# A change to a kernel

A Trainium2 kernel in raw Bass. Each change is traced through the code before it is run; then its result is given, and at the end why.

## The inputs

From the reference program:

~~~python
kernel_name = 'mk_sandwich_d1_jaxref_r8_ff4c01'
_drawn_inputs = setup_inputs
def setup_inputs(seed: int=0):
    np.random.seed(seed)
    _w = jnp.asarray
    def _L0_attn_setup():
        import jax, jax.numpy as jnp
        import numpy as np
        B, S, EMB = (2, 256, 512)
        NHEADS, KVHEADS, HEAD_D = (32, 8, 128)
        SPLITS = (NHEADS * HEAD_D, KVHEADS * HEAD_D, KVHEADS * HEAD_D)
        key = jax.random.key(seed)
        k1, k2, k3 = jax.random.split(key, 3)
        q = jax.random.normal(k1, (B, S, EMB), dtype=jnp.float32)
        w_qkv = jax.random.normal(k2, (sum(SPLITS), EMB), dtype=jnp.float32) * 0.02
        w_dense = jax.random.normal(k3, (EMB, NHEADS * HEAD_D), dtype=jnp.float32) * 0.02
        return {'q': q, 'w_qkv': w_qkv, 'w_dense': w_dense}
    _L0_attn_in = _L0_attn_setup()
    def _L0_ffn_setup():
        import jax, jax.numpy as jnp
        import numpy as np
        BS = 128
        FP8_MAX = 448.0
        def act_quant(x):
            T, K = x.shape
            xb = x.reshape(T, K // BS, BS)
            amax = jnp.max(jnp.abs(xb), axis=-1)
            scale = amax / FP8_MAX + 1e-12
            xq = (xb / scale[:, :, None]).reshape(T, K)
            return (xq, scale)
        def linear_dsv3(x, wq, w_scale):
            T, K = x.shape
            N = wq.shape[0]
            xq, xs = act_quant(x)
            xdq = (xq.reshape(T, K // BS, BS) * xs[:, :, None]).reshape(T, K)
            wdq = (wq.reshape(N // BS, BS, K // BS, BS) * w_scale[:, None, :, None]).reshape(N, K)
            return xdq @ wdq.T
        key = jax.random.key(seed)
        ks = jax.random.split(key, 4)
        DIM, INTER = (512, 1792)
        def make_qweight(k, n, m):
            w = jax.random.normal(k, (n, m), dtype=jnp.float32) * 0.02
            wb = w.reshape(n // BS, BS, m // BS, BS)
            amax = jnp.max(jnp.abs(wb), axis=(1, 3))
            scale = amax / FP8_MAX + 1e-12
            wq = (wb / scale[:, None, :, None]).reshape(n, m)
            return (wq, scale)
        x = jax.random.normal(ks[0], (2, 128, DIM), dtype=jnp.float32)
        w1, w1_scale = make_qweight(ks[1], INTER, DIM)
        w3, w3_scale = make_qweight(ks[2], INTER, DIM)
        w2, w2_scale = make_qweight(ks[3], DIM, INTER)
        return {'x': x, 'w1': w1, 'w1_scale': w1_scale, 'w3': w3, 'w3_scale': w3_scale, 'w2': w2, 'w2_scale': w2_scale}
    _L0_ffn_in = _L0_ffn_setup()
    _d = {'L0_attn_q': _L0_attn_in['q'], 'L0_attn_w_qkv': _L0_attn_in['w_qkv'], 'L0_attn_w_dense': _L0_attn_in['w_dense'], 'L0_ffn_w1': _L0_ffn_in['w1'], 'L0_ffn_w1_scale': _L0_ffn_in['w1_scale'], 'L0_ffn_w3': _L0_ffn_in['w3'], 'L0_ffn_w3_scale': _L0_ffn_in['w3_scale'], 'L0_ffn_w2': _L0_ffn_in['w2'], 'L0_ffn_w2_scale': _L0_ffn_in['w2_scale']}
    _x0 = _d['L0_attn_q']
    _d['L0_attn_q'] = jax.random.normal(jax.random.fold_in(jax.random.key(seed), 1), (1, 1024, 512), dtype=_x0.dtype)
    del _x0
    return _d
def setup_inputs(seed=0):
    import zlib
    import numpy as np
    out = dict(_drawn_inputs(seed))
    spreads = {}
    factors = {}
    for name, (base, spread) in spreads.items():
        noise = np.random.default_rng([zlib.crc32(name.encode()), seed]).standard_normal(out[name].shape)
        drawn = base * np.exp(spread * noise) if base else spread * noise
        out[name] = jnp.asarray(drawn.astype(out[name].dtype))
    for name, factor in factors.items():
        out[name] = (out[name] * factor).astype(out[name].dtype)
    return out
~~~

## The kernel

This version passes the check below. Parts that the changes do not touch are left out, as marked.

~~~python
from contextlib import ExitStack
import concourse.bass as bass
from concourse import mybir
F32 = mybir.dt.float32
F32R = mybir.dt.float32r
ALU = mybir.AluOpType
ACT = mybir.ActivationFunctionType
AXX = mybir.AxisListType.X
P = 128
BANK = 512
KB = 1024
NEG = -1.0e38
# ... lines 13 to 15 left out
def sandwich_kernel(nc, x, w_v, w_qk, w_dense, w_up, w_down, s_up, s_down, out):
    S, D = x.shape
    G, HG = w_dense.shape[0], w_dense.shape[2]
    KT = D // P
    NT = S // P
# ... lines 21 to 24 left out
    TPB = BANK // P
    T = G * NT
# ... lines 27 to 30 left out
    ORDER = [t for a in range(NT // 2) for t in (NT // 2 - 1 - a, NT - 1 - a)]
    LAST = ORDER[:NT - 2] + [ORDER[NT - 1], ORDER[NT - 2]]
    TILES = ORDER * (G - 1) + LAST
# ... lines 34 to 42 left out
    VALUES = ([(i, 0) for i in range(NT)] + [(i, 1) for i in range(NT // 2, NT)] + [(i, 1) for i in range(NT // 2)])
    def p_banks(t):
        return (TILES[t] + TPB) // TPB
# ... lines 46 to 52 stand in the diff
        s, g, items, following, two = t % NT, t // NT, [], t < T - 1, p_banks(t) == 2
        last = g == G - 1
        if t == 0:
            shares = [[], [], [], []]
        elif not two:
            shares = [[], [0], [1], [2, 3]]
        else:
            shares = [[], [0], [1], []] if following else [[], [0, 1], [], [2]]
        exps = [("E", t + 1, h) for h in range(HG) if following and not swapped(t + 1, h)]
        for h in range(HG):
            items.append(("P", t, 0, h))
            if following and not swapped(t + 1, h):
                items.append(("S", t + 1, h))
            if h >= 1:
                items += exps[:1]
# ... lines 68 to 71 left out
            if t == 1 and h == 0:
                items.append(("RQ", 3))
            if h == 2 and T - NT <= t < T - 2:
                items.append(("RQ", t + 2))
            if not last and s in (4, 5) and h % 2:
# ... lines 77 to 83 stand in the diff
                          ("P", t, 1, 2), ("PV", t, 0), ("P", t, 1, 3), ("PV", t, 1)]
            else:
                items += [("P", t, 1, 0), ("Y", t - 1, 3), ("P", t, 1, 1), ("P", t, 1, 2), ("PV", t, 0), ("PV", t, 1),
                          ("P", t, 1, 3)]
        items += exps if not two else []
        if t >= 1:
            items.append(("A", t - 1))
        if t == T - NT:
            items.append(("zeros",))
        if t == 0:
            items.append(("mask",))
        if last:
            if not following:
                items.append(("X", 0))
        elif s in (4, 6):
            items.append(("D", g + 1, (s - 4) // 2))
        items += [("PV", t, j) for j in range(2 if two else 0, TILES[t] + 1)]
        items.append(("O", t))
        return items
# ... lines 103 to 123 stand in the diff
        ATTENTION += pair_items(t - 2)
    ATTENTION += [("PV", T - NT - 1, j) for j in range(TILES[T - NT - 1] + 1)] + [("O", T - NT - 1)]
    ATTENTION += [item for t in range(T - NT, T) for item in step_items(t)]
# ... lines 127 to 169 stand in the diff
    SOFT = {item: k for k, item in enumerate([(0, u) for u in range(HG)] + [item[1:] for item in ATTENTION if item[0] == "S"])}
    assert list(SOFT)[HG:] == [item[1:] for item in ATTENTION if item[0] == "E"]
    LAST_SCORE = [max(SOFT[t, u] for u in range(HG)) for t in range(T)]
    ACT_NORMS = {("P", 59, 1, 3): [("square_y", 0), ("norm_y", 0)], ("P", 60, 0, 0): [("square_x1", 0), ("square_y", 1)],
                 ("E", 61, 2): [("square_y", 2)], ("E", 62, 2): [("norm_y", 1)],
# ... lines 175 to 206 left out
    def keys_of(t, u):
        return (TILES[t] + 1) * P if swapped(t, u) else TILES[t] * P + SPAN * (u + 1)
    def swap_count(t, h):
        return SWAPPED.index(t) + 1
    def score_offset(n):
        return max(0, 2 * P - (n - BANK)) if n > BANK else 0
    with ExitStack() as ctx:
        base = -(-nc.sbuf_base // 64) * 64
        def at(name, kb, shape, dt=F32):
            return nc.alloc_sbuf_tensor_at(name, shape, dt, offset=base + int(kb * KB))
        def sem(name):
            return ctx.enter_context(nc.semaphore(name))
        PARTS = ("hi", "lo")
# ... lines 220 to 231 left out
        pT = [at(f"pT_{p}", 16 * n, [P, NT, BANK], F32R) for n, p in enumerate(PARTS)]
        pT_short = [at(f"pT_short_{p}", 162 + 8 * n, [P, TPB, BANK], F32R) for n, p in enumerate(PARTS)]
        wd = [[at(f"wd{e}_{p}", (182, 32)[e] + 8 * n, [P, HG, D], F32R) for n, p in enumerate(PARTS)] for e in range(2)]
        v = [[at(f"v{e}_{p}", (206, 48)[e] + 4 * n, [P, NT, P], F32R) for n, p in enumerate(PARTS)] for e in range(2)]
        probs_short = at("probs_short", 56, [P, HG, BANK])
# ... lines 237 to 245 stand in the diff
        y = at("y", 84, [P, NT, D])
        qT = [[at(f"qT{e}_{p}", 150 + 4 * e + 2 * n, [P, HG * P], F32R) for n, p in enumerate(PARTS)] for e in range(3)]
        q_raw = [at(f"q_raw{e}", 178 + 2 * e, [P, HG * P]) for e in range(2)]
        raw_wd = at("raw_wd", 134, [P, HG, D])
        xn1T = [at(f"xn1T_{p}", 100 + 16 * n, [P, KT, S], F32R) for n, p in enumerate(PARTS)]
# ... lines 251 to 266 left out
        mask = small("mask", [P, S])
# ... lines 268 to 279 left out
        g_sb = mask[:, 0:2 * CW].rearrange("p (s c) -> p s c", s=2)
        h_sb = mask[:, 2 * CW:4 * CW].rearrange("p (s c) -> p s c", s=2)
# ... lines 282 to 288 stand in the diff
        psO, psY = psOY[:, 0, :], psOY[:, 1, :]
        quad_bank = [psT[:, 0, :], psT[:, 1, :], psO, psY]
        x_in = [sem(f"x_in{i}") for i in range(NT)]
        scales_in = sem("scales_in")
        wv0_in = [sem(f"wv0_in{k}") for k in range(KT)]
        wv1_in = sem("wv1_in")
        raw_in = [sem(f"raw_in{e}") for e in range(2)]
        v_out = [sem(f"v_out{e}") for e in range(3)]
# ... lines 297 to 303 stand in the diff
        pool_passed, dve_passed, pool_step, ffn_step = (sem(n) for n in ("pool_passed", "dve_passed", "pool_step",
                                                                         "ffn_step"))
        wv_hi, wv_lo_pool, wv_lo_dve = sem("wv_hi"), sem("wv_lo_pool"), sem("wv_lo_dve")
        stat_x, rstd_x, offset_x, xn_ready = (sem(n) for n in ("stat_x", "rstd_x", "offset_x", "xn_ready"))
        x_full, x_hi, x_lo, x32_ready = (sem(n) for n in ("x_full", "x_hi", "x_lo", "x32_ready"))
        vu_full, vu_done = sem("vu_full"), sem("vu_done")
        tsum_ready, tf_hi, tf_lo = sem("tsum_ready"), sem("tf_hi"), sem("tf_lo")
        ssum_ready, wa_hi, wa_lo, ws_hi, ws_lo = (sem(n) for n in ("ssum_ready", "wa_hi", "wa_lo", "ws_hi", "ws_lo"))
        p_full, w_done, a_done = sem("p_full"), sem("w_done"), sem("a_done")
        q_hi, q_lo, kv_hi, kv_lo = (sem(n) for n in ("q_hi", "q_lo", "kv_hi", "kv_lo"))
        wd_ready = sem("wd_ready")
        stat_fin, rstd_fin = sem("stat_fin"), sem("rstd_fin")
        mean_y, var_y, rstd_y, off_y, yn_ready = (sem(n) for n in ("mean_y", "var_y", "rstd_y", "off_y", "yn_ready"))
        mean_x, x1_ready, var_x1, rstd_x1, off_x1, x1n_ready = (sem(n) for n in ("mean_x", "x1_ready", "var_x1", "rstd_x1",
                                                                                "off_x1", "x1n_ready"))
        own_step, xn1_ready = sem("own_step"), sem("xn1_ready")
        t_full, t_hi, t_done = sem("t_full"), sem("t_hi"), sem("t_done")
        s_full, s_done, e_done, r_done, p_ready = (sem(n) for n in ("s_full", "s_done", "e_done", "r_done", "p_ready"))
        o_full, o_hi, o_done, y_full, y_done = (sem(n) for n in ("o_full", "o_hi", "o_done", "y_full", "y_done"))
        scaled, up_ready, down_ready = sem("scaled"), sem("up_ready"), sem("down_ready")
        gu_full, g_done, h_made, h_step, h_scaled, h_ready = (sem(n) for n in ("gu_full", "g_done", "h_made", "h_step",
                                                                              "h_scaled", "h_ready"))
        ht_full, ht_hi, ht_done, d_full, d_done = (sem(n) for n in ("ht_full", "ht_hi", "ht_done", "d_full", "d_done"))
        z_ready, fin_ready, last_ready = sem("z_ready"), sem("fin_ready"), sem("last_ready")
# ... lines 328 to 330 left out
        def x_rows(t, i):
            first = 2 * B11 if i < NT // 2 else 2 * T4
# ... lines 333 to 337 left out
        def from_units(tile):
            return tile[:].rearrange("p (u b q) -> p b u q", u=HG, b=HG)
        def by_head(tile):
            return tile[:].rearrange("p (b u q) -> p b u q", u=HG, b=HG)
        def pT_of(t):
            return pT_short if t + 1 in SWAPPED else pT
        def turned(item):
            _, t, b, h = item
            return [u[:, b * TPB:min((b + 1) * TPB, TILES[t] + 1), h * P:(h + 1) * P] for u in pT_of(t)]
        def whole_row(t, u):
            if swapped(t, u):
                return probs_long[:, u, 0:keys_of(t, u)]
            buffer, n = (probs_mid, mid) if t == T - 2 else (probs_long, S) if TILES[t] >= TPB else (probs_short, BANK)
            return buffer[:, u, n - (TILES[t] + 1) * P:n]
        def column(t, u):
            return slice(SOFT[t, u] % (2 * HG), SOFT[t, u] % (2 * HG) + 1)
        def swap_number(t, u):
# ... lines 355 to 365 stand in the diff
        def _(sp):
            def load_x(i):
                sp.dma_start(xt[:, i, :], x[i * P:(i + 1) * P, :]).then_inc(x_in[i], 16)
            def load_kv(g):
                e = g % 2
                sp.dma_start(kT[e][1][:].bitcast(F32), k_scr[g]).then_inc(kv_in[e], 16)
# ... lines 372 to 394 stand in the diff
                if n >= 2:
                    sp.wait_ge(wa_lo, 3 * (n - 1))
# ... lines 397 to 442 left out
            sp.wait_ge(outA, 16 * QUADS)
            sp.wait_ge(outB, 16 * QUADS)
# ... lines 445 to 454 stand in the diff
                    if g >= 1:
                        sp.wait_ge(o_full, g * NT)
# ... lines 457 to 479 left out
        def _(pool):
# ... lines 481 to 484 left out
            def low(dst, source, hi):
                return nc.gpsimd.tensor_tensor(dst, source, hi.bitcast(F32), ALU.subtract)
            def values_weight(f, k):
                pool.wait_ge(wv_hi, f * KT + k + 1)
                cols = slice(f * BANK, (f + 1) * BANK)
                low(wv[1][:, k, cols], raw[f][:, k, :], wv[0][:, k, cols]).then_inc(wv_lo_pool, 1)
# ... lines 491 to 506 left out
            def weight_blocks(n):
                for k, (block_, f, e) in enumerate(((A11, 0, 0), (A12, 0, 1), (A22, 1, 1))):
                    pool.wait_ge(wa_hi, 3 * n + k + 1)
                    low(wf[n % 2][1][:, block_], raw[n % 2][:, 2 * e:2 * e + 2, f * 2 * P:(f + 1) * 2 * P],
                        wf[n % 2][0][:, block_]).then_inc(wa_lo, 1)
            def restore_kv(g, piece):
                pool.wait_ge(kv_hi, g * PIECES_KV + piece + 1)
                hi, lo = restored(g % 2, piece)
# ... lines 515 to 522 stand in the diff
                    if g >= 2:
                        pool.wait_ge(y_full, (g - 1) * NT)
                hi, lo = (t[:, h, :] for t in wd[g % 2])
                nc.gpsimd.tensor_scalar(hi, raw_wd[:, h, :], 1.0, 1.0, ALU.mult, ALU.mult).then_inc(pool_step, 1)
                pool.wait_ge(pool_step, g * HG + h + 1)
                low(lo, raw_wd[:, h, :], hi).then_inc(wd_ready, 1)
            def norm_head(t, h):
                pool.wait_ge(r_done, softmax_count(t, h))
                row = whole_row(t, h)[:, 0:keys_of(t, h)]
                nc.gpsimd.tensor_scalar(row, row, rsum[:, column(t, h)], 1.0, ALU.mult, ALU.mult).then_inc(p_ready, 1)
            def wait_apart():
                pool.sem_inc(pool_passed, 1)
            def prepare(c, slot, k):
# ... lines 536 to 544 left out
                nc.gpsimd.tensor_tensor(blocks, blocks, scales, ALU.mult).then_inc(ffn_step, 1)
                pool.wait_ge(ffn_step, step + 1)
                wait_apart()
                nc.gpsimd.tensor_scalar(hi, source, 1.0, 1.0, ALU.mult, ALU.mult).then_inc(ffn_step, 1)
                pool.wait_ge(ffn_step, step + 2)
                low(lo, source, hi).then_inc(done, 1)
# ... lines 551 to 554 left out
            def quantise_hidden(n, slot):
                pool.wait_ge(h_scaled, n + 1)
                wait_apart()
                for b in range(CB):
                    block_ = h_sb[:, slot, b * P:(b + 1) * P]
                    last = nc.gpsimd.tensor_scalar(block_, block_, hr[:, slot, b:b + 1], hs[:, slot, b:b + 1], ALU.mult,
                                                   ALU.mult)
                last.then_inc(h_ready, 1)
# ... lines 563 to 611 left out
            nc.gpsimd.memset(ident[:], 0.0).then_inc(const_ready, 1)
            pool.wait_ge(const_ready, 2)
            nc.gpsimd.affine_select(out=ident[:], in_=ident[:], compare_op=ALU.not_equal, fill=1.0, base=0,
                                    pattern=[[-1, P]], channel_multiplier=1).then_inc(const_ready, 1)
# ... lines 616 to 625 left out
            nc.gpsimd.memset(mask[:], 0.0).then_inc(const_ready, 1)
            pool.wait_ge(const_ready, 4)
            for b in range(HG):
                corner = mask[b * SPAN:(b + 1) * SPAN, S - SPAN:S]
                nc.gpsimd.affine_select(out=corner, in_=corner, compare_op=ALU.is_ge, fill=NEG, base=0,
                                        pattern=[[-1, SPAN]], channel_multiplier=1).then_inc(const_ready, 1)
            pool.wait_ge(const_ready, 4 + HG)
# ... lines 633 to 651 left out
            for u in range(HG - 1):
                nc.gpsimd.memset(probs_short[:, u, BANK - SPAN * (HG - 1 - u):BANK], 0.0).then_inc(const_ready, 1)
            for h in range(HG):
                norm_head(0, h)
# ... lines 656 to 662 stand in the diff
                elif kind == "RKV":
                    restore_kv(*args)
                elif kind == "RQ":
                    restore_q(*args)
                elif kind == "D":
                    for h in (0, 1):
                        split_dense(args[0], 2 * args[1] + h)
# ... lines 670 to 682 stand in the diff
                    norms(*norm)
            with pool.Fori(0, (C - 3) // 2) as r:
# ... lines 685 to 691 left out
        def _(act):
# ... lines 693 to 696 left out
            def values_weight(f, k):
# ... lines 698 to 701 left out
                nc.scalar.copy(wv[0][:, k, f * BANK:(f + 1) * BANK], raw[f][:, k, :]).then_inc(wv_hi, 1)
            def hi_of_x(i):
                act.wait_ge(x_full, i + 1)
                bank = psS[:, i % 4 // 2, i % 2 * BANK:(i % 2 + 1) * BANK]
                nc.scalar.copy(x_rows(xf[0], i), bank.rearrange("p (k c) -> p k c", c=P)).then_inc(x_hi, 1)
            def take_values(u):
# ... lines 708 to 710 left out
                nc.scalar.copy(vout[:, u % 3, :], quad_bank[u % 4]).then_inc(vu_done, 1)
            def hi_of_sum(k):
# ... lines 713 to 715 left out
                nc.scalar.copy(xf[0][:, 2 * (T1 + k):2 * (T1 + k) + 2, :], tsum[:, k]).then_inc(tf_hi, 1)
# ... lines 717 to 721 left out
            def weight_sums(n):
                for k in range(4):
                    act.wait_ge(ssum_ready, 4 * n + (1, 3, 2, 4)[k])
                    nc.scalar.copy(wf[n % 2][0][:, S1 + k], ssum[:, k]).then_inc(ws_hi, 1)
            def restore_kv(g, piece):
                if piece == 0:
                    act.wait_ge(kv_in[g % 2], 32 * (g // 2 + 1))
# ... lines 729 to 738 stand in the diff
                src = psT[:, TURN[item] % 2, 0:dst.shape[1] * P].rearrange("p (a b) -> p a b", b=P)
                nc.scalar.copy(dst, src).then_inc(t_hi, 1)
            def hi_of_swap(t, u):
                act.wait_ge(swap_turned, swap_number(t, u))
                act.wait_ge(o_full, t - 1)
                nc.scalar.copy(pT[0][:, 0:TILES[t] + 1, u * P:(u + 1) * P], squared(t, u)).then_inc(swap_hi, 1)
            def exponentials(t, h):
                act.wait_ge(s_done, softmax_count(t, h))
                row = whole_row(t, h)[:, 0:keys_of(t, h)]
# ... lines 748 to 750 left out
            def square(src, bias, var, done):
# ... lines 752 to 775 left out
            def silu_gate(n, slot):
                act.wait_ge(gu_full, n + 1)
                nc.scalar.activation(g_sb[:, slot, :], psS[:, slot, 0:CW], ACT.Silu).then_inc(g_done, 1)
            def hi_of_hidden(n, slot):
                act.wait_ge(ht_full, n + 1)
                nc.scalar.copy(hT[0][:, slot, :], psS[:, slot, BANK:BANK + CW]).then_inc(ht_hi, 1)
# ... lines 782 to 809 left out
            for q in range(QUADS):
# ... lines 811 to 816 left out
                nc.scalar.copy(p1[:], quad_bank[0]).then_inc(a_done, 1)
# ... lines 818 to 823 left out
                nc.scalar.copy(cA[:, 0:BANK], quad_bank[0]).then_inc(a_done, 1)
# ... lines 825 to 832 left out
                for piece in FIRST_KV.get(q, ()):
                    restore_kv(0, piece)
                if q in FIRST_Q:
# ... lines 836 to 842 stand in the diff
                elif kind == "H":
                    hi_of_swap(*args)
                elif kind == "E":
# ... lines 846 to 850 left out
                elif kind == "O":
                    act.wait_ge(o_full, args[0] + 1)
                    nc.scalar.copy(by_head(oT[0]), from_units(psO)).then_inc(o_hi, 1)
# ... lines 854 to 870 left out
        def _(dve):
            own = [0]
            def link(instruction):
                own[0] += 1
                instruction.then_inc(own_step, 1)
                dve.wait_ge(own_step, own[0])
# ... lines 877 to 891 left out
            def x_offset(i):
                dve.wait_ge(rstd_x, i + 1)
                nc.vector.tensor_scalar(nmean[:, i:i + 1], mv[:, i, 0:1], rstd[:, i:i + 1], -1.0, ALU.mult,
                                        ALU.mult).then_inc(offset_x, 1)
# ... lines 896 to 918 left out
            def masked_max(t, h):
                dve.wait_ge(s_full, softmax_count(t, h))
# ... lines 921 to 933 stand in the diff
            def inverse_sum(t, h):
                dve.wait_ge(e_done, softmax_count(t, h))
                nc.vector.reciprocal(rsum[:, column(t, h)], lsum[:, column(t, h)]).then_inc(r_done, 1)
            def lo_of_turn(item):
                hi, lo = turned(item)
                dve.wait_ge(t_hi, TURN[item] + 1)
# ... lines 940 to 949 stand in the diff
                hi, lo = [v_[:, 0:TILES[t] + 1, u * P:(u + 1) * P] for v_ in pT]
                lo_part(lo, squared(t, u), hi).then_inc(swap_lo, 1)
# ... lines 952 to 962 left out
            def norms(kind, n):
# ... lines 964 to 969 left out
                elif kind == "offset_y":
                    dve.wait_ge(rstd_y, n + 1)
                    nc.vector.tensor_scalar(yoff[:, col], ymean[:, col], rstd[:, col], None, ALU.mult).then_inc(off_y, 1)
                elif kind == "offset_x1":
                    i = LAST[n]
                    dve.wait_ge(rstd_x1, n + 1)
                    nc.vector.tensor_scalar(xoff[:, col], xmean[:, i:i + 1], rstd1[:, col], None,
                                            ALU.mult).then_inc(off_x1, 1)
# ... lines 978 to 988 left out
            def tile_scales(n):
                tile, slot = y[:, LAST[n], :], n % 2
# ... lines 991 to 994 left out
                for b in range(KT):
                    block_ = tile[:, b * P:(b + 1) * P]
                    last = nc.vector.tensor_scalar(block_, block_, qr[:, slot, b:b + 1], qs[:, slot, b:b + 1], ALU.mult,
                                                   ALU.mult)
                last.then_inc(xn1_ready, 1)
            def lo_of_xn1(i):
                hi, lo = (tile_of(t, LAST[i]) for t in xn1T)
# ... lines 1002 to 1041 left out
            for q in range(QUADS):
# ... lines 1043 to 1049 left out
                if q == QUADS - 1:
                    dve.wait_ge(const_ready, 4 + HG)
# ... lines 1052 to 1076 left out
                dve.wait_ge(p_full, 7 * q + 7)
                if q >= 1:
                    dve.wait_ge(outA, 16 * q)
# ... lines 1080 to 1086 stand in the diff
                elif kind == "T":
                    turn_squares(*args)
                elif kind == "H":
# ... lines 1090 to 1096 left out
                elif kind == "O":
                    dve.wait_ge(o_hi, args[0] + 1)
                    lo_part(by_head(oT[1]), from_units(psO), by_head(oT[0])).then_inc(o_done, 1)
# ... lines 1100 to 1140 left out
        def _(pe):
            def product(dst, pieces, start=True, stop=True, resumed=False):
                terms = [t for lhs, rhs in pieces for t in split_passes(lhs, rhs)]
                for k, (a, b) in enumerate(terms):
                    last = nc.tensor.matmul(dst, a, b, start=(start and k == 0), stop=(stop and k == len(terms) - 1),
                                            skip_group_check=resumed)
                return last
            def turn_tile(bank, src):
                for m in range(KT):
                    last = nc.tensor.transpose(bank[:, m * P:(m + 1) * P], src[:, m * P:(m + 1) * P], ident[:])
# ... lines 1151 to 1159 left out
            def values(u):
# ... lines 1161 to 1166 left out
                for k in range(KT):
# ... lines 1168 to 1171 left out
                    last = product(quad_bank[u % 4], [([x_rows(t, i)[:, k, :] for t in xf],
                                                       [t[:, k, f * BANK:(f + 1) * BANK] for t in wv])],
                                   start=(k == 0), stop=(k == KT - 1))
                last.then_inc(vu_full, 1)
            def quad(q, between):
# ... lines 1177 to 1180 left out
                for k, (name, bank, a, b) in enumerate(PRODUCTS):
# ... lines 1182 to 1200 left out
                            start=name not in ("P2", "P3"), resumed=name in ("P2", "P3")).then_inc(p_full, 1)
                    if k == 1:
                        for h in between:
# ... lines 1204 to 1210 stand in the diff
                if softmax_count(t, h) > 2:
                    pe.wait_ge(s_done, softmax_count(t, h) - 2)
                at_, key, slot = score_offset(n), 0, SOFT[t, h] % 2
# ... lines 1214 to 1222 stand in the diff
                    last = product(psS[:, slot, at_ + key:at_ + key + cols],
                                   [(queries, [u[:, key:key + cols] for u in kT[e]])])
                    key += cols
                last.then_inc(s_full, 1)
            def turn_probs(item):
                _, t, b, h = item
                turn = TURN[item]
                if turn >= 2:
                    pe.wait_ge(t_done, turn - 1)
# ... lines 1232 to 1238 left out
                for j in range(b * TPB, min((b + 1) * TPB, TILES[t] + 1)):
                    last = nc.tensor.transpose(bank[:, (j % TPB) * P:(j % TPB + 1) * P],
                                               whole_row(t, h)[:, j * P:(j + 1) * P], ident[:])
                last.then_inc(t_full, 1)
            def weighted_values(t, j):
                i = TILES[t]
                if j == 0:
                    if t == 0:
                        pe.wait_ge(w_done, 5 * QUADS - 3)
                    else:
                        pe.wait_ge(o_done, t)
# ... lines 1250 to 1256 stand in the diff
                    last = nc.tensor.matmul(psO, a, b, start=(j == 0 and k == 0), stop=(j == i and k == 2))
                if j == i:
                    last.then_inc(o_full, 1)
            def output_share(t, h):
# ... lines 1261 to 1269 left out
                for k, (a, b) in enumerate(terms):
                    last = nc.tensor.matmul(psY, a, b, start=(h == 0 and k == 0), stop=(h == HG - 1 and k == 2))
                if h == HG - 1:
                    last.then_inc(y_full, 1)
            def turn_xn1(i):
                if i >= 0:
                    pe.wait_ge(t_done, T_ATT + i - 1)
# ... lines 1277 to 1283 left out
            def turn_hidden(n, slot):
# ... lines 1285 to 1287 left out
                for m in range(CB):
                    last = nc.tensor.transpose(psS[:, slot, BANK + m * P:BANK + (m + 1) * P],
                                               h_sb[:, slot, m * P:(m + 1) * P], ident[:])
                last.then_inc(ht_full, 1)
# ... lines 1292 to 1298 left out
            pe.wait_ge(const_ready, 3)
# ... lines 1300 to 1306 left out
            for q in range(QUADS):
                if q == QUADS - 1:
# ... lines 1309 to 1315 stand in the diff
                elif kind == "P":
                    turn_probs(item)
                elif kind == "PV":
# ... lines 1319 to 1323 left out
                elif kind == "GU":
                    if args == [0]:
                        pe.wait_ge(up_ready, KT)
                        pe.wait_ge(s_done, T * HG)
                    pe.wait_ge(t_done, T_ATT + args[0] + 1)
                    gate_up(args[0], args[0] % 2, LAST[args[0]], up_w[0])
                elif kind == "DN":
                    if args == [0]:
                        pe.wait_ge(down_ready, CB)
                        pe.wait_ge(y_done, T)
# ... lines 1334 to 1350 left out
def kernel(L0_attn_q, L0_attn_w_qkv, L0_attn_w_dense, L0_ffn_w1, L0_ffn_w1_scale, L0_ffn_w3, L0_ffn_w3_scale,
# ... lines 1352 to 1356 left out
    S, D = x.shape
    KT, G, HG, C = D // P, 8, 4, 7
# ... lines 1359 to 1381 left out
    arrays, args = {}, []
    for name, a in (("x", x), ("w_v", w_v), ("w_qk", w_qk), ("w_dense", w_dense), ("w_up", w_up), ("w_down", w_down),
                    ("s_up", s_up), ("s_down", s_down)):
        arrays[f"in_{name}"] = np.ascontiguousarray(a)
        args.append(nc.dram_tensor(f"in_{name}", a.shape, F32, kind="ExternalInput").ap())
    args.append(nc.dram_tensor("result", (S, D), F32, kind="ExternalOutput").ap())
# ... lines 1388 to 1390 left out
~~~

## The check

Each version is built for the chip and then run in the instruction-level simulator with its race detector on. The run must end, and the outputs must be finite and agree with the reference within bounds. A version can fail by a data race, a semaphore race, a deadlock, NaN or inf, wrong values, a read of memory that it has not written, or a refusal by the build. The simulator fills memory that was never written with NaN and refuses most reads of bytes that still belong to an earlier tile. The race detector takes semaphore waits and drains, with what follows from them, as order. Queue order serves between TensorE's matmuls and transposes, except in the row-tile case below; on another engine it does not order a compute instruction's write after an earlier compute instruction's read, whatever the distance. It also counts as data races, when nothing orders them, two engines on one PSUM bank and 32-partition quadrant, reads included; two matmuls from different row tiles of one tiling mode into one bank and quadrant; and two Pool instructions in which different Q7 cores both read or both write the same 16 partitions, the cores being counted from each operand's start partition. A wait on an engine's compute instruction covers its earlier compute instructions. Most reads of SBUF or PSUM bytes last written under another tensor's name are refused, padding included.

## Change 1, to the kernel above

~~~diff
--- before.py
+++ after.py
@@ -46,7 +46,7 @@
     PIECES_KV = 4
     SPAN = P // HG
     SWAPPED = range(3, T - NT, 2)
-    SWAPS = (3, 2)
+    SWAPS = (3, 2, 1)
     def swapped(t, u):
         return t in SWAPPED and u in SWAPS
     def step_items(t):
@@ -77,7 +77,8 @@
                 items.append(("RKV", g + 1, (s - 4) * 2 + h // 2))
         if t == 1:
             return items + [("P", t, 1, 0), *exps, ("Y", t - 1, 2), ("P", t, 1, 1), ("Y", t - 1, 3), ("P", t, 1, 2),
-                            ("P", t, 1, 3), ("A", t - 1), ("S", 3, 3), ("S", 3, 2)]
+                            ("P", t, 1, 3), ("A", t - 1),
+                            *[("S", 3, u) for u in SWAPS]]
         if two:
             if following:
                 items += [("P", t, 1, 0), *exps, ("Y", t - 1, 2), ("P", t, 1, 1), ("Y", t - 1, 3),
@@ -103,21 +104,25 @@
     def pair_items(t):
         g, s, last = t // NT, t % NT, TILES[t]
         turns = [("P", t + 1, 0, h) for h in range(HG)]
-        items = [("PV", t, 0), ("E", t + 2, 3), ("PV", t, 1), turns[0], ("PV", t, 2), ("E", t + 2, 2),
-                 turns[1], ("PV", t, 3), ("PV", t, 4)]
+        own = [h for h in range(HG) if not swapped(t + 2, h)]
+        items = [("PV", t, 0), *[("E", t + 2, u) for u in SWAPS[:1]], ("PV", t, 1), turns[0], ("PV", t, 2),
+                 *[("E", t + 2, u) for u in SWAPS[1:2]], turns[1], ("PV", t, 3), *[("E", t + 2, u) for u in SWAPS[2:3]],
+                 ("PV", t, 4), *[("E", t + 2, u) for u in SWAPS[3:]]]
         for j in range(5, last + 1):
             items += [*turns[j - 3:j - 2], ("PV", t, j)]
-        items += [("O", t), *turns[max(2, last - 2):], ("S", t + 2, 0), ("S", t + 2, 1), ("RQ", t + 3), ("Y", t, 0), ("Y", t, 1),
-                  ("E", t + 2, 0), ("Y", t, 2), ("E", t + 2, 1), ("Y", t, 3), ("T", t + 2, 3), ("A", t), ("T", t + 2, 2),
-                  ("RQ", t + 4), ("H", t + 2, 3)]
-        items += [("PV", t + 1, j) for j in range(TILES[t + 1] + 1)] + [("O", t + 1), ("H", t + 2, 2)]
+        items += [("O", t), *turns[max(2, last - 2):], *[("S", t + 2, u) for u in own], ("RQ", t + 3), ("Y", t, 0),
+                  ("Y", t, 1), *[("E", t + 2, u) for u in own[:1]], ("Y", t, 2), *[("E", t + 2, u) for u in own[1:]],
+                  ("Y", t, 3), ("A", t), *[("T", t + 2, u) for u in SWAPS], ("RQ", t + 4),
+                  *[("H", t + 2, u) for u in SWAPS[:2]]]
+        items += [("PV", t + 1, j) for j in range(TILES[t + 1] + 1)] + [("O", t + 1), *[("H", t + 2, u) for u in SWAPS[2:]]]
         items += [("S", t + 3, 0), ("S", t + 3, 1), ("E", t + 3, 0), ("S", t + 3, 2), ("E", t + 3, 1), ("S", t + 3, 3),
                   ("E", t + 3, 2)]
         if s in (3, 5):
             items += [("RKV", g + 1, s - 3), ("RKV", g + 1, s - 2), ("D", g + 1, (s - 3) // 2)]
-        far = [("S", t + 4, u) for u in SWAPS if swapped(t + 4, u)] + [None, None]
-        items += [("Y", t + 1, 0), far[0], ("E", t + 3, 3), ("P", t + 2, 0, 0), ("Y", t + 1, 1), far[1], ("P", t + 2, 0, 1),
-                  ("Y", t + 1, 2), ("P", t + 2, 1, 0), ("Y", t + 1, 3), ("P", t + 2, 1, 1), ("A", t + 1)]
+        far = [("S", t + 4, u) for u in SWAPS if swapped(t + 4, u)] + [None] * HG
+        last_turns = [("P", t + 2, b, h) for b in range(2) for h in own] + [None] * HG
+        items += [("Y", t + 1, 0), far[0], ("E", t + 3, 3), last_turns[0], ("Y", t + 1, 1), far[1], last_turns[1],
+                  ("Y", t + 1, 2), far[2], last_turns[2], ("Y", t + 1, 3), far[3], last_turns[3], ("A", t + 1)]
         return [item for item in items if item]
     ATTENTION = [item for t in range(2) for item in step_items(t)]
     for t in SWAPPED:
@@ -127,43 +132,6 @@
     ATTENTION += [("X", 1), ("GU", 0), *[("Y", T - 1, h) for h in range(HG)], ("A", T - 1), ("X", 2), ("GU", 1), ("TH", 0)]
     for n in range(2, NT):
         ATTENTION += [("X", n + 1)] * (n + 1 < NT) + [("GU", n), ("DN", n - 2), ("TH", n - 1)]
-    PE_MOVES = {("S", 0, 0): -12.1, ("S", 0, 2): -14.6, ("P", 1, 1, 0): -24.3, ("S", 1, 1): 13.7, ("Y", 1, 1): 8.1,
-                ("Y", 1, 2): 7, ("P", 2, 0, 0): 13.4, ("S", 2, 0): -6.5, ("S", 2, 2): -12.9, ("S", 2, 3): -37,
-                ("Y", 2, 0): 5.9, ("P", 3, 1, 0): 19.3, ("S", 3, 2): -13.1, ("S", 3, 3): -31.9, ("P", 4, 0, 0): -22,
-                ("S", 4, 1): -14.5, ("S", 4, 2): -10.2, ("S", 4, 3): -15.6, ("Y", 4, 0): 7.8, ("P", 5, 0, 1): 8.2,
-                ("P", 5, 1, 1): 11.3, ("P", 6, 0, 0): -8.7, ("P", 6, 0, 1): -20, ("P", 6, 0, 2): 6.1, ("S", 6, 0): -4.3,
-                ("S", 6, 2): -8.8, ("S", 6, 3): -19, ("P", 7, 0, 1): -14.1, ("S", 7, 2): -27.3, ("Y", 7, 3): 6.4}
-    ACT_MOVES = {("E",): 0.6, ("H",): 2.9, ("RQ",): -16.5, ("E", 0, 0): -4.8, ("E", 0, 2): 38.9, ("E", 0, 3): 9.9,
-                 ("RQ", 0): 3.2, ("E", 1, 1): -10.1, ("E", 1, 2): -22.3, ("H", 1, 2): 9.5, ("P", 1, 0, 0): -26.8,
-                 ("RKV", 1): -21.6, ("E", 2, 1): 16.5, ("E", 2, 2): -25.9, ("P", 2, 0, 2): 17.3, ("RKV", 2): -23.9,
-                 ("E", 3, 0): 10.2, ("E", 3, 2): -59.8, ("E", 3, 3): -3.8, ("P", 3, 1, 0): 20.4, ("E", 4, 3): 5.6,
-                 ("O", 4): 13.4, ("RQ", 4): 19.2, ("E", 5, 3): -30.6, ("H", 5, 3): 18, ("P", 5, 1, 1): 18.7,
-                 ("E", 6, 1): -17.1, ("H", 7, 2): 16.8, ("P", 7, 0, 0): 8.5, ("P", 7, 1, 0): 5.2, ("P", 7, 1, 1): -7.7}
-    DVE_MOVES = {("H",): 3, ("O",): -1.7, ("T",): 1.8, ("A", 0): 6.2, ("E", 0, 0): 19.1, ("E", 0, 1): 15.2,
-                 ("E", 0, 2): -19.5, ("S", 0, 0): -13.1, ("S", 0, 1): -3.9, ("S", 0, 2): -14.7, ("S", 0, 3): 14.3,
-                 ("E", 1, 1): -9.8, ("E", 1, 2): -26.3, ("E", 1, 3): -3.2, ("H", 1, 3): 7.6, ("P", 1, 0, 0): -23.4,
-                 ("P", 1, 1, 0): -11.6, ("P", 1, 1, 1): 9.4, ("S", 1, 2): -12.9, ("E", 2, 1): -15, ("E", 2, 2): -16.2,
-                 ("P", 2, 0, 2): 11.8, ("S", 2, 0): -14.1, ("S", 2, 2): -10.4, ("S", 2, 3): -33.1, ("E", 3, 3): -10.8,
-                 ("H", 3, 3): 13.9, ("O", 3): -3.8, ("P", 3, 0, 0): 7, ("S", 3, 3): -32, ("T", 3, 3): -1.1,
-                 ("E", 4, 3): 2.2, ("O", 4): 11.5, ("P", 4, 0, 1): -17.4, ("P", 4, 0, 2): -12.6, ("S", 4, 0): -5,
-                 ("S", 4, 1): -19.9, ("S", 4, 2): -17, ("E", 5, 2): -40.9, ("E", 5, 3): -4, ("H", 5, 3): 15.9,
-                 ("P", 5, 0, 1): 21.3, ("P", 5, 1, 0): -7.1, ("S", 5, 2): 1.1, ("S", 5, 3): -24, ("T", 5, 2): -7.9,
-                 ("T", 5, 3): 10.5, ("E", 6, 1): 10.9, ("P", 6, 0, 1): 2.3, ("S", 6, 0): -1.2, ("S", 6, 2): -26.7,
-                 ("S", 6, 3): -27.7, ("E", 7, 2): -44, ("H", 7, 2): 8.2, ("P", 7, 0, 0): -5.4, ("P", 7, 1, 0): -11.3,
-                 ("S", 7, 2): 4.1, ("T", 7, 2): 5.9}
-    POOL_MOVES = {("RQ",): -15.6, ("D", 0): 16.6, ("E", 0, 1): 50.4, ("E", 0, 2): -26.6, ("E", 1, 1): -23.3,
-                  ("RKV", 2): 22.1, ("RQ", 2): 37.9, ("E", 3, 0): -24.9, ("E", 3, 3): 20.4, ("RKV", 3): -14.2,
-                  ("RQ", 4): 24.4, ("E", 5, 3): -24.1, ("E", 7, 0): -19.7}
-    def in_order(moves):
-        first, end = ATTENTION.index(("PV", 1, 0)), ATTENTION.index(("O", T - NT - 1)) + 1
-        pairs = ATTENTION[first:end]
-        def place(k):
-            kind, *args = pairs[k]
-            name = (kind, args[1]) if kind in ("RKV", "D") else (kind, args[0] % NT, *args[1:])
-            return k + moves.get((kind,), 0) + moves.get(name, 0)
-        waiting = {kind: [item for item in reversed(pairs) if item[0] == kind] for kind, *_ in pairs}
-        return [*ATTENTION[:first], *(waiting[pairs[k][0]].pop() for k in sorted(range(len(pairs)), key=place)),
-                *ATTENTION[end:]]
     TURN = {item: k for k, item in enumerate(item for item in ATTENTION if item[0] == "P")}
     T_ATT = len(TURN)
     assert T_ATT % 2 == 0
@@ -237,9 +205,8 @@
         probs_long = at("probs_long", 100, [P, HG, S])
         mid = (TILES[T - 2] + 1) * P
         probs_mid = at("probs_mid", 116, [P, HG, mid])
-        back = [at(f"back{e}", 116 + 4 * e, [P, S]) for e in range(2)]
-        square = [at(f"square{e}", 124 + 4 * e, [P, S]) for e in range(2)]
-        mask_2 = at("mask_2", 68, [P, HG, 2 * P])
+        square = [at(f"square{u}", 116 + 4 * u, [P, S]) for u in range(HG)]
+        masks = [at(f"mask_{u}", (142, 64, 68)[u], [P, HG, 2 * P]) for u in range(HG - 1)]
         junk = [at(f"junk{e}", 64 + 2 * e, [P, D]) for e in range(2)]
         oT = [at(f"oT_{p}", 72 + 2 * n, [P, BANK], F32R) for n, p in enumerate(PARTS)]
         kT = [[at(f"kT{e}_{p}", (198, 76)[e] + 4 * n, [P, S], F32R) for n, p in enumerate(PARTS)] for e in range(2)]
@@ -282,7 +249,7 @@
         v_scr = nc.dram_tensor("v_scr", [G, P, NT, P], F32, kind="Internal").ap()
         k_scr = nc.dram_tensor("k_scr", [G, P, S], F32, kind="Internal").ap()
         q_scr = nc.dram_tensor("q_scr", [G * HG, P, S], F32, kind="Internal").ap()
-        p_scr = nc.dram_tensor("p_scr", [2, P, S], F32, kind="Internal").ap()
+        p_scr = nc.dram_tensor("p_scr", [HG, P, S], F32, kind="Internal").ap()
         psS = ctx.enter_context(nc.psum_tensor("psS", [P, 2, S], F32))
         psT = ctx.enter_context(nc.psum_tensor("psT", [P, 2, BANK], F32))
         psOY = ctx.enter_context(nc.psum_tensor("psOY", [P, 2, BANK], F32))
@@ -297,7 +264,7 @@
         outA, outB = sem("outA"), sem("outB")
         kv_in = [sem(f"kv_in{e}") for e in range(2)]
         q_in = [sem(f"q_in{e}") for e in range(2)]
-        swap_out, swap_in = [sem(f"swap_out{e}") for e in range(2)], [sem(f"swap_in{e}") for e in range(2)]
+        swap_out, swap_in = [sem(f"swap_out{u}") for u in range(HG)], [sem(f"swap_in{u}") for u in range(HG)]
         swap_turned, swap_hi, swap_lo = (sem(n) for n in ("swap_turned", "swap_hi", "swap_lo"))
         wd_in, ffn_in, out_done, ffn_free = sem("wd_in"), sem("ffn_in"), sem("out_done"), sem("ffn_free")
         const_ready = sem("const_ready")
@@ -355,11 +322,11 @@
             return len(SWAPS) * SWAPPED.index(t) + SWAPS.index(u) + 1
         def squared(t, u):
             m = TILES[t] + 1
-            return square[SWAPS.index(u)][:, 0:m * P].rearrange("p (k r) -> p k r", k=m)
+            return square[u][:, 0:m * P].rearrange("p (k r) -> p k r", k=m)
         def split_passes(a, b):
             (a_hi, a_lo), (b_hi, b_lo) = a, b
             return [(a_hi, b_hi), (a_hi, b_lo), (a_lo, b_hi)]
-        MASK_2 = 4 + HG + 2 * (HG - 1)
+        MASKS = 4 + HG + 2 * (HG - 1)
         FIRST_KV = {11: (0, 1), 12: (2, 3)}
         FIRST_Q = {13: 0, 14: 1}
         @block.sync
@@ -372,23 +339,18 @@
                 sp.dma_start(v[e][1][:].bitcast(F32), v_scr[g]).then_inc(kv_in[e], 16)
             def load_q(t):
                 g, i = t // NT, TILES[t]
-                for u in range(HG):
-                    lo = i * P + u * SPAN
-                    sp.dma_start(q_raw[t % 2][:, u * P:(u + 1) * P].rearrange("p (b q) -> p b q", b=HG),
-                                 q_scr[g * HG:(g + 1) * HG, :, lo:lo + SPAN].transpose([1, 0, 2])).then_inc(q_in[t % 2], 16)
+                sp.dma_start(q_raw[t % 2][:].rearrange("p (b q) -> p b q", b=HG),
+                             q_scr[g * HG:(g + 1) * HG, :, i * P:(i + 1) * P].transpose([1, 0, 2])).then_inc(q_in[t % 2], 16)
             def swap_away(t, u):
-                e = SWAPS.index(u)
                 sp.wait_ge(p_ready, softmax_count(t, u))
-                sp.dma_start(p_scr[e, :, 0:keys_of(t, u)], whole_row(t, u)).then_inc(swap_out[e], 16)
+                sp.dma_start(p_scr[u, :, 0:keys_of(t, u)], whole_row(t, u)).then_inc(swap_out[u], 16)
             def swap_back(t, u):
-                e, m = SWAPS.index(u), TILES[t] + 1
-                sp.wait_ge(swap_out[e], 16 * swap_count(t, u))
-                if swap_count(t, u) > 1:
-                    sp.wait_ge(swap_turned, swap_number(t - 2, u))
+                sp.wait_ge(swap_out[u], 16 * swap_count(t, u))
+                row, m = whole_row(t, u), TILES[t] + 1
                 for c in range(HG):
-                    sp.dma_start(back[e][c * SPAN:(c + 1) * SPAN, 0:m * P].rearrange("q (a x) -> q a x", a=HG),
-                                 p_scr[e, :, c * SPAN * m:(c + 1) * SPAN * m].rearrange("(a q) x -> q a x", a=HG)
-                                 ).then_inc(swap_in[e], 16)
+                    sp.dma_start(row[c * SPAN:(c + 1) * SPAN, :].rearrange("q (a x) -> q a x", a=HG),
+                                 p_scr[u, :, c * SPAN * m:(c + 1) * SPAN * m].rearrange("(a q) x -> q a x", a=HG)
+                                 ).then_inc(swap_in[u], 16)
             def load_dense(g):
                 sp.dma_start(raw_wd[:], w_dense[g]).then_inc(wd_in, 16)
             def load_half(n):
@@ -445,10 +407,11 @@
             for t in range(2, T):
                 g, n = divmod(t, NT)
                 if t - 3 in SWAPPED:
-                    for u in SWAPS:
+                    for k, u in enumerate(SWAPS):
                         swap_away(t - 3, u)
-                    for u in SWAPS:
-                        swap_back(t - 3, u)
+                        if k >= 1:
+                            swap_back(t - 3, SWAPS[k - 1])
+                    swap_back(t - 3, SWAPS[-1])
                 sp.wait_ge(q_lo, t - 1)
                 load_q(t)
                 if n == 4 and g + 1 < G:
@@ -515,8 +478,8 @@
                 low(lo, lo.bitcast(F32), hi).then_inc(kv_lo, 1)
             def restore_q(t):
                 pool.wait_ge(q_hi, t + 1)
-                hi, lo = (u[:] for u in qT[t % 3])
-                low(lo, q_raw[t % 2][:], hi).then_inc(q_lo, 1)
+                hi, lo = (from_units(u) for u in qT[t % 3])
+                low(lo, by_head(q_raw[t % 2]), hi).then_inc(q_lo, 1)
             def split_dense(g, h):
                 if h == 0:
                     pool.wait_ge(wd_in, 16 * g + 16)
@@ -656,7 +619,7 @@
             pool.wait_ge(p_full, 7 * QUADS)
             for u in range(HG - 1):
                 nc.gpsimd.memset(probs_long[:, u, S - SPAN * (HG - 1 - u):S], 0.0).then_inc(const_ready, 1)
-            for item in in_order(POOL_MOVES):
+            for item in ATTENTION:
                 kind, *args = item
                 if kind == "E":
                     norm_head(*args)
@@ -670,13 +633,17 @@
                 elif kind == "GU":
                     quantise_hidden(args[0], args[0] % 2)
                 elif kind == "mask":
-                    nc.gpsimd.memset(mask_2[:], 0.0).then_inc(const_ready, 1)
-                    pool.wait_ge(const_ready, MASK_2 + 1)
-                    nc.gpsimd.tensor_scalar(mask_2[:, 2, 2 * P - SPAN:2 * P], mask[:, S - SPAN:S], 1.0, 1.0, ALU.mult,
-                                            ALU.mult).then_inc(const_ready, 1)
-                    nc.gpsimd.memset(mask_2[:, 3, 2 * P - SPAN:2 * P], NEG).then_inc(const_ready, 1)
+                    for u in range(HG - 1):
+                        end = masks[u][:, :, 2 * P - SPAN:2 * P]
+                        nc.gpsimd.memset(masks[u][:], 0.0).then_inc(const_ready, 1)
+                        pool.wait_ge(const_ready, MASKS + 3 * u + 1)
+                        nc.gpsimd.memset(end[:, u + 1:HG, :], NEG).then_inc(const_ready, 1)
+                        nc.gpsimd.tensor_scalar(end[:, u, :], mask[:, S - SPAN:S], 1.0, 1.0, ALU.mult,
+                                                ALU.mult).then_inc(const_ready, 1)
                 elif kind == "zeros":
                     pool.wait_ge(swap_lo, len(SWAPS) * len(SWAPPED))
+                    for u in range(HG - 1):
+                        nc.gpsimd.memset(probs_long[:, u, S - SPAN * (HG - 1 - u):S], 0.0).then_inc(const_ready, 1)
                     for u in range(HG - 1):
                         nc.gpsimd.memset(probs_mid[:, u, mid - SPAN * (HG - 1 - u):mid], 0.0).then_inc(const_ready, 1)
                 for norm in POOL_NORMS.get(item, ()):
@@ -729,10 +696,10 @@
                 hi, lo = restored(g % 2, piece)
                 nc.scalar.copy(hi, lo.bitcast(F32)).then_inc(kv_hi, 1)
             def restore_q(t):
-                act.wait_ge(q_in[t % 2], 16 * HG * (t // 2 + 1))
+                act.wait_ge(q_in[t % 2], 16 * (t // 2 + 1))
                 if t >= 3:
                     act.wait_ge(s_full, LAST_SCORE[t - 3] + 1)
-                nc.scalar.copy(qT[t % 3][0][:], q_raw[t % 2][:]).then_inc(q_hi, 1)
+                nc.scalar.copy(from_units(qT[t % 3][0]), by_head(q_raw[t % 2])).then_inc(q_hi, 1)
             def hi_of_turn(item):
                 dst = turned(item)[0]
                 act.wait_ge(t_full, TURN[item] + 1)
@@ -836,7 +803,7 @@
                     restore_q(FIRST_Q[q])
             exponentials(0, 2)
             exponentials(0, 3)
-            for item in in_order(ACT_MOVES):
+            for item in ATTENTION:
                 kind, *args = item
                 if kind == "P":
                     hi_of_turn(item)
@@ -921,13 +888,11 @@
                 n, first, keys = keys_of(t, h), score_offset(keys_of(t, h)), mask[:, S - keys_of(t, h):S]
                 if swapped(t, h):
                     first = BANK - n // 2
-                if h in SWAPS and t - 2 in SWAPPED and p_banks(t) == 2:
-                    dve.wait_ge(swap_out[SWAPS.index(h)], 16 * swap_count(t - 2, h))
                 out, scores = whole_row(t, h)[:, 0:n], psS[:, SOFT[t, h] % 2, first:first + n]
-                if swapped(t, h) and h == 2:
-                    dve.wait_ge(const_ready, MASK_2 + 3)
+                if swapped(t, h) and h < HG - 1:
+                    dve.wait_ge(const_ready, MASKS + 3 * (HG - 1))
                     out, scores = (u.rearrange("p (c x) -> p c x", c=HG) for u in (out, scores))
-                    keys = mask_2[:, :, 2 * P - n // HG:2 * P]
+                    keys = masks[h][:, :, 2 * P - n // HG:2 * P]
                 nc.vector.tensor_tensor_reduce(out=out, in0=scores, in1=keys, scale=-SCALE, scalar=-NEG,
                                                op0=ALU.add, op1=ALU.min,
                                                accum_out=negmax[:, column(t, h)]).then_inc(s_done, 1)
@@ -940,10 +905,10 @@
                 src = psT[:, TURN[item] % 2, 0:lo.shape[1] * P].rearrange("p (a b) -> p a b", b=P)
                 lo_part(lo, src, hi).then_inc(t_done, 1)
             def turn_squares(t, u):
-                e, m = SWAPS.index(u), TILES[t] + 1
-                dve.wait_ge(swap_in[e], 16 * HG * swap_count(t, u))
-                nc.vector.transpose(square[e][:, 0:m * P].rearrange("p (k a q) -> p a k q", k=m, a=HG),
-                                    back[e][:, 0:m * P].rearrange("p (a k x) -> p a k x", a=HG, k=m)
+                m = TILES[t] + 1
+                dve.wait_ge(swap_in[u], 16 * HG * swap_count(t, u))
+                nc.vector.transpose(square[u][:, 0:m * P].rearrange("p (k a q) -> p a k q", k=m, a=HG),
+                                    whole_row(t, u).rearrange("p (a k x) -> p a k x", a=HG, k=m)
                                     ).then_inc(swap_turned, 1)
             def lo_of_swap(t, u):
                 dve.wait_ge(swap_hi, swap_number(t, u))
@@ -1080,7 +1045,7 @@
                 nc.vector.tensor_tensor(cA[:, BANK:S], quad_bank[3], u2[:], ALU.add).then_inc(w_done, 1)
             inverse_sum(0, 2)
             inverse_sum(0, 3)
-            for item in in_order(DVE_MOVES):
+            for item in ATTENTION:
                 kind, *args = item
                 if kind == "P":
                     lo_of_turn(item)
@@ -1204,7 +1169,7 @@
                             scores(0, h)
             def scores(t, h):
                 n, e = keys_of(t, h), t // NT % 2
-                if h in (0, SWAPS[0]):
+                if h == (SWAPS[0] if t in SWAPPED else 0) or t in SWAPPED and h == 0:
                     pe.wait_ge(q_lo, t + 1)
                     if t % NT <= 1:
                         pe.wait_ge(kv_lo, (t // NT) * PIECES_KV + 2)
@@ -1214,9 +1179,10 @@
                 queries = [u[:, h * P:(h + 1) * P] for u in qT[t % 3]]
                 if swapped(t, h):
                     for c, lo in ((0, BANK - n // 2), (2, BANK)):
-                        dst = psS[:, slot, lo:lo + n // 2].rearrange("p (c k x) -> p c k x", c=2, x=SPAN)
-                        last = product(dst, [(queries, [u[:, 0:n].rearrange("p (k c x) -> p c k x", c=HG, x=SPAN)[:, c:c + 2]
-                                                        for u in kT[e]])])
+                        m = TILES[t] if c == 2 and h < 2 else TILES[t] + 1
+                        dst = psS[:, slot, lo:lo + n // 2].rearrange("p (c k x) -> p c k x", c=2, x=SPAN)[:, :, 0:m]
+                        last = product(dst, [(queries, [u[:, 0:n].rearrange("p (k c x) -> p c k x", c=HG,
+                                                                            x=SPAN)[:, c:c + 2, 0:m] for u in kT[e]])])
                     key = n
                 while key < n:
                     cols = max(2 * P, min(BANK - (at_ + key) % BANK, n - key))
@@ -1250,7 +1216,9 @@
                     if t % NT == 0:
                         pe.wait_ge(kv_lo, (t // NT + 1) * PIECES_KV)
                 if j % TPB == 0:
-                    pe.wait_ge(t_done, TURN["P", t, j // TPB, 1 if t in SWAPPED else HG - 1] + 1)
+                    turned_here = [h for h in range(HG) if not swapped(t, h)]
+                    if turned_here:
+                        pe.wait_ge(t_done, TURN["P", t, j // TPB, turned_here[-1]] + 1)
                 if t in SWAPPED and j == 0:
                     pe.wait_ge(swap_lo, swap_number(t, SWAPS[-1]))
                 for k, (a, b) in enumerate(split_passes([u[:, j, :] for u in v[t // NT % 2]], [u[:, j, :] for u in pT_of(t)])):
@@ -1309,7 +1277,7 @@
                     scores(0, 0)
                     scores(0, 1)
                 quad(q, (2, 3) if q == QUADS - 1 else ())
-            for item in in_order(PE_MOVES):
+            for item in ATTENTION:
                 kind, *args = item
                 if kind == "S":
                     scores(*args)
~~~

### Trace

1. The hunks, in order.
 - `SWAPS` gains unit 1.
 - `step_items(1)` issues `("S", 3, u)` for three units.
 - `pair_items` is rebuilt for three swapped units plus `own` = [0].
 - All `*_MOVES` and `in_order` go, so Pool, ACT, DVE and PE all walk `ATTENTION`.
 - `back` goes; `square` becomes four tiles at 116+4u; `masks` sit at 142, 64 and 68.
 - `p_scr` and `swap_out`/`swap_in` are indexed by u.
 - `MASK_2` becomes `MASKS`.
 - `load_q` is one DMA with 16 increments; `swap_back` writes into `whole_row`.
 - The SP loop interleaves away and back.
 - Pool builds three masks, and "zeros" also clears tails of `probs_long`.
 - ACT `restore_q` permutes; DVE drops a `swap_out` wait; `turn_squares` reads `whole_row`.
 - PE changes the `q_lo` condition, the last-tile columns of swapped scores, and the `t_done` wait.

2. Constants. T = 64 and NT = 8, so `ORDER` is 3,7,2,6,1,5,0,4. `SWAPPED` is 3,5,...,55, whose TILES are 6,5,4,7,.... Even steps before 56 have TILES at most 3 and use `probs_short`. `swap_number` becomes 3·index + position + 1, and items T and H come in the order 3,2,1, so the counts agree. Score order for t=3 is 3,2,1,0 and the E order is the same, so the SOFT assertion holds.

3. Query load. `load_q(t)` posts 16 per call, and ACT waits `16 * (t // 2 + 1)`: t=2 waits 32, t=3 waits 32, one load per parity each time. `q_raw` now holds (b, u·q), read through `by_head`; `qT` is (u, b, q), written through `from_units`. Both views are p b u q. Closed by `nc.scalar.copy(from_units(qT[t % 3][0]), by_head(q_raw[t % 2]))`.

4. Do the mask counts fit? const_ready reaches 3 with ident, 4 with mask, 8 after the corners, 11 after `probs_short` and 14 after `probs_long`. `MASKS` = 4+4+6 = 14. For u=0 Pool waits 15; for u=1 it waits 18, all earlier increments plus its own memset; DVE waits 23. Each mask is zero for c<u, triangular at c=u and NEG beyond, which is right for unit u. `masks[1]` covers 64 to 68 KiB, the bytes of `junk`, but masks are last read at t=55 and the printed ACT norms begin at item 59. Occupants of 142 to 146 are among left-out lines.

5. Are unwritten scores read? For h=1, c=2 the matmul covers `0:m` with m = TILES[t], so the last 32 columns of groups 2 and 3 keep older data. `psS` was written earlier under the same name (`hi_of_x` reads all four of its banks), so the data is finite. The Trainium skill's PSUM page says that first_mm clears bits and not data, and that unwritten bytes stay readable. The mask holds NEG there, so the probability is 0. No fault.

6. Could the in-place swap race? `swap_back` waits `swap_out[u], 16 * swap_count(t, u)`, so the outgoing read is over before the row is overwritten. DVE's `turn_squares` waits 64 per trip on `swap_in[u]`, matching four DMAs. The next writer of that row is `masked_max(t+2, u)`, a DVE write after a DVE read. Between them stands `lo_of_swap`, which waits `swap_hi`, which ACT raised after `swap_turned`. That closes the removed wait too, including t=57 after t=55.

7. Deadlock? SP at iteration 6 waits `p_ready` of (3,3), (3,2), (3,1). Those E items open `pair_items(1)`, before T(3,·). RQ(5) needs load_q(5), issued at iteration 5, before the swap. Iteration 8 follows load_q(7), which needs `q_lo` 6, i.e. RQ(5), also in pair 1. Pool, ACT, DVE and PE take one order and the dependences seen point backwards. No cycle appears.

8. PE waits before PV. For odd t, `turned_here` is [0] and P(t,0,0), P(t,1,0) are in `last_turns`; `swap_lo` is awaited at unit 1, the last. H(t+2,u) waits `o_full` t+1, reached by PV(t). Consistent.

9. What happens to the zero tails of `probs_long`? Columns S-96, S-64 and S-32 onward of units 0, 1, 2 are cleared at the start. With TILES 7 a swapped row has 1024 keys. Before the change the last 32 columns of unit 2 were group c=3, tile 7, masked to probability 0, and the returned data went to `back`. Now `row[c * SPAN:(c + 1) * SPAN, :]` brings other partitions' data into these columns, so the tails of units 1 and 2 become nonzero. The last such row is t=49; 51, 53 and 55 have at most 896 keys and stay clear of the tails. Step 57 (TILES 7, unswapped) needs the tails zero again, which is why the "zeros" item gained its memset loop.

10. Does that memset come before its reader by a wait? In `step_items(56)`, TILES is 3, so `two` is false. Its `exps` are E(57,0..3), placed in the h loop or by `items += exps if not two else []`; then come `("A", 55)` and only then `("zeros",)`. On Pool, `norm_head(57, h)` for all four units therefore precedes the memset of `probs_long[:, u, S - SPAN * (HG - 1 - u):S]`. The `p_ready` increments for row 57 come from instructions before the memset and cannot cover it.

11. The reader is `turn_probs(("P", 57, 1, h))` in step 57. It transposes `whole_row(t, h)[:, j * P:(j + 1) * P]` for j up to 7, tails included. The natural wait is `p_ready` of (57,h); lines 1232 to 1238 are left out. Other paths from Pool after "zeros":
 - `p_ready` of E(58,·) serves P(58,·).
 - RQ(59) raises the `q_lo` value needed by S(59,·) in step 58; S(58,·) needs RQ(58), which is in step 56 before "zeros".
 - The memsets raise `const_ready`, whose printed PE wait is 3 and DVE wait 23, both met long before.
 - `t_done` and `t_hi` come from DVE and ACT, which wait on no later Pool instruction here.
 So nothing printed orders the memset before the PE read.

12. Was the old zeros item safe? It cleared only `probs_mid`, used by row 62, whose E items follow on Pool, so `p_ready` covered it. The new `probs_long` loop serves row 57, whose E items are already past. The opposite hazard, memset against P(55,1,0), is closed: E(57,·) waits `r_done`, which follows DVE's `lo_of_turn` of that item.

13. Weighing. The swap path, the masks and the query permutation hold on the printed lines. The fault is Pool's memset of the `probs_long` tails against PE's transposes of row 57: two engines, same SBUF bytes, no wait between. In time the memset probably lands first, so values could be right, but between two engines the detector counts only waits and drains, with what follows from them. A left-out wait that PE meets before these transposes and that covers the memset, such as one on `const_ready` in `turn_probs`, would be an escape. The forecast is a data race.

Verdict before the run: it fails with a data race (chance of passing: 14 in 100).

### Result

The version failed with a data race.

~~~text
RaceCondition: Single-core race (core 0)
READ(probs_long_82) without proper synchronization with prior op WRITE(probs_long_82) which is Pool instruction #511, but this READ is only synchronized with Pool instructions through #507.
Prior Instruction I-2106 :  PL Memset wait:S[swap_lo]>=81 out=[dt.float32@probs_long_82_set+928:[[4096, 128], [1, 96]]] mode=Const constant=0  update:S[const_ready]++1
Current Instruction I-13727 :  PE Matmult out=[dt.float32@psT_set+384:[[1024, 128], [1, 128]]] in=[dt.float32@ident_123_set:[[128, 128], [1, 128]], dt.float32@probs_long_82_set+896:[[4096, 128], [1, 128]]] start_tensor_calc=True stop_tensor_calc=True is_transpose=True tile_size=(128, 128) tile_position=(0, 0)  update:S[t_full]++1
~~~

## Trying a fix

Steps 9 to 11 found it: Pool's memset #511, `probs_long` +928, 96 columns, is unit 0's tail; PE's transpose at +896 reads tile 7, synchronized only through #507. Clearing must precede `E(57,h)`; unit 0, never swapped, needs none, and clearing it earlier would race `P(55,1,0)`.

~~~diff
--- before.py
+++ after.py
@@ -60,4 +60,6 @@
             shares = [[], [0], [1], []] if following else [[], [0, 1], [], [2]]
         exps = [("E", t + 1, h) for h in range(HG) if following and not swapped(t + 1, h)]
+        if t == T - NT:
+            items.append(("zeros",))
         for h in range(HG):
             items.append(("P", t, 0, h))
@@ -90,6 +92,4 @@
         if t >= 1:
             items.append(("A", t - 1))
-        if t == T - NT:
-            items.append(("zeros",))
         if t == 0:
             items.append(("mask",))
@@ -643,5 +643,5 @@
                 elif kind == "zeros":
                     pool.wait_ge(swap_lo, len(SWAPS) * len(SWAPPED))
-                    for u in range(HG - 1):
+                    for u in range(1, HG - 1):
                         nc.gpsimd.memset(probs_long[:, u, S - SPAN * (HG - 1 - u):S], 0.0).then_inc(const_ready, 1)
                     for u in range(HG - 1):
~~~

The memsets now precede the `norm_head(57, h)` calls, so their `p_ready` increments cover the clearing. The wait for 81 on `swap_lo` covers the last swapped use of units 1 and 2 and of the squares under `probs_mid`; its H items stand in the pair before, so no cycle appears. Unit 0 keeps its zeros. The risk is a later fault hidden so far, likely among left-out occupants of 142 to 146 KiB. Passing is favoured. Chance of passing: 77 in 100.

The patched version passed the check.

The run confirms that dropping unit 0's clear, the write of the reported pair, and clearing the tails of units 1 and 2 before row 57's normalisations removes the race and brings no deadlock; the patched version was not run on a chip. This cures the fault. The `probs_mid` clear moves along though it needed no move. That clearing "must precede `E(57,h)`" is too strict: a wait by PE on the memsets' `const_ready` count before row 57's turns would order them too. That clearing unit 0 this early would race `P(55,1,0)` rests on the code, as no run tried it.

## Why change 1 failed

The rule is the check's: a PE read after a Pool write needs a wait that covers the write. A wait on an engine's compute instruction covers its earlier compute instructions, not later ones.

The kernel before the change cleared only `probs_mid` there, for later row 62, and its returned rows went to `back`, so the tails of `probs_long` were zero when row 57 was turned.

On a chip the named pair writes zeros over zeros. Units 1 and 2, under the same missing wait, hold returned data since row 49, so a late clear would feed stale probabilities. The Trainium skill's architecture page calls unsynchronised access a real hazard. Not run on a chip.

The trace in hindsight. The forecast was right. Steps 10 and 11 decided it, and they hold. Step 8's "For odd t" is too wide: `turned_here` is [0] only for the swapped rows 3 to 55, and the odd rows 1 and 57 to 63 turn all four units. Step 11 rested on left-out lines for the wait in `turn_probs`; the message shows that no wait there covers the memset. That the wait is on `p_ready` of row 57, on which the patch relies, still rests on those lines; the passing run fits it. Step 13's "the memset probably lands first" was a guess; the message names the memset as the prior instruction, and on a chip it was not run. Step 9 named the tails of units 1 and 2 as those made nonzero, which holds; the reported pair is unit 0, whose clear is needless. The occupants of 142 to 146 KiB, left open in step 4, drew no complaint in the patched version.

To carry over. When a change adds a write to an existing item of a shared schedule, check that a wait of its reader, direct or through other engines, covers that write, and that the earlier readers of those bytes are covered too.
